# A change to a kernel

A Trainium2 kernel in raw Bass. Each change is traced through the code before it is run; then its result is given, and at the end why.

## The inputs

From the reference program:

~~~python
kernel_name = 'mk_rec_standalone_d1_rec_r8_0dc4d7'
~~~

The reference program's inputs, by name, type and shape:

~~~text
r_x_idx: int32 [2048, 26]
L0_rec_embed_table: float32 [26, 12500, 16]
L0_rec_w1_table: float32 [26, 12500]
L0_rec_w1_bias: float32 [1]
L0_rec_mlp_w1: float32 [416, 400]
L0_rec_mlp_b1: float32 [400]
L0_rec_mlp_w2: float32 [400, 400]
L0_rec_mlp_b2: float32 [400]
L0_rec_mlp_w3: float32 [400, 1]
L0_rec_mlp_b3: float32 [1]
L0_rec_cin_w0: float32 [128, 26, 26]
L0_rec_cin_w1: float32 [128, 128, 26]
L0_rec_cin_w2: float32 [128, 128, 26]
L0_rec_lin_w: float32 [384, 1]
L0_rec_lin_b: float32 [1]
~~~

## The kernel

This version passes the check below. Parts that the changes do not touch are left out, as marked.

~~~python
from contextlib import ExitStack
import numpy as np
import concourse.bass as bass
from concourse import mybir
F32 = mybir.dt.float32
F32R = mybir.dt.float32r
F16 = mybir.dt.float16
I32 = mybir.dt.int32
ALU = mybir.AluOpType
ACT = mybir.ActivationFunctionType
AX = mybir.AxisListType
P = 128
BANK = 512
QUAD = BANK // P
GROUPS = (9, 9, 8)
LOOKS = 4
FIRST_LOOK = 2
LATER = 2
EARLY = 18
PER_UNIT = 2
COLS = 98
WIDE = 26
SHARES = 4
def look_tables():
    rows = np.arange(P)[:, None] + P * np.arange(SHARES)[None, :]
    return rows.astype(np.float32), np.broadcast_to(np.arange(WIDE, dtype=np.float32), (P, WIDE))
def pair_tables(f_all, one, low, lin_row):
    first = [sum(GROUPS[:g]) for g in range(3)]
    within = [(first[g] + i, first[g] + j) for g in range(3) for i in range(GROUPS[g]) for j in range(i, GROUPS[g])]
    cross = [(first[g] + i, first[h] + j) for g, h in ((0, 1), (0, 2), (1, 2))
             for i in range(GROUPS[g]) for j in range(GROUPS[h])]
    nw = len(within)
    place = {p: n for n, p in enumerate(within)}
    columns = within + [None, cross[-1]] + cross[:-1] + [(x,) for x in range(f_all)]
    pick = np.zeros((P, 2, len(columns)), np.float32)
    for e in range(2):
        for c, pair in enumerate(columns):
            if pair is None:
                pick[one, e, c] = 1.0
            else:
                for x in pair:
                    pick[f_all * e + x, e, c] = 1.0
                    pick[low + f_all * e + x, e, c] = 1.0
    to_sq = np.zeros((P, 3, P), np.float32)
    for g in range(3):
        for i in range(GROUPS[g]):
            for j in range(GROUPS[g]):
                a, b = sorted((first[g] + i, first[g] + j))
                row = i * GROUPS[g] + j
                if a == b:
                    to_sq[row, g, place[a, a]] = 1.0
                else:
                    to_sq[row, g, place[a, b]] = 0.5
                    to_sq[row, g, place[a, a]] = -0.5
                    to_sq[row, g, place[b, b]] = -0.5
    cross_sq = np.zeros((P, 2, P), np.float32)
    for n, (a, b) in enumerate(cross):
        for x in (a, b):
            cross_sq[n % P, n // P, place[x, x]] = -0.5
    cross_sq[(len(cross) - 1) % P, 1, P - 1] = 0.5
    put = np.zeros((P, lin_row + f_all), np.float32)
    for x in range(f_all):
        put[x, lin_row + x] = 1.0
    fm = np.zeros((P, 5), np.float32)
    for g in range(3):
        n = GROUPS[g]
        fm[0:n * n, g] = 0.5 * (1.0 - np.eye(n)).reshape(-1)
    fm[:, 3] = 1.0
    fm[0:len(cross) - P, 4] = 1.0
    flat = [np.eye(P, dtype=np.float32), to_sq, cross_sq, put, fm, *look_tables()]
    return pick.reshape(P, -1), np.concatenate([x.reshape(P, -1) for x in flat], axis=1)
def deepfm_cin_kernel(nc, x_idx, rows, w1_bias, mlp_w1, mlp_b1, mlp_w2, mlp_b2, mlp_w3, mlp_b3,
                      cin_w0, cin_w1, cin_w2, lin_w, lin_b, out):
    N, F = x_idx.shape
    R = rows.shape[1]
    D = R - 1
    V = rows.shape[0] // F
    K = cin_w0.shape[0]
    H = mlp_w1.shape[1]
    T = N // P
    HALF = F // 2
    N1, N2, N3 = GROUPS
    F2, F3 = N1, N1 + N2
    NW = sum(n * (n + 1) // 2 for n in GROUPS)
    ROW1 = NW
    NROW = NW + 1
    ORD = [N1 * N1, N2 * N2, N3 * N3]
    X12, X13, X23 = N1 * N2, N1 * N3, N2 * N3
    NX_ = X12 + X13 + X23
    WO = [0, ORD[0], ORD[0] + ORD[1]]
    XO = sum(ORD)
    LINO = XO + NX_
    NCOL = LINO + F
    NC = 3
    LIN = 96
    CK = [P, P, LIN + F]
    NQ = 4
    NU = NQ * NC
    NX = 2
    NPROD = NX + NU
    RING = 3
    C8 = D // 2
    XR = 2 * F
    ONE = XR
    LO = 64
    XK = LO + XR
    HR = H - 3 * P
    REST = LO + HR + 1
    HALF_P = P // 2
    LAST = V - COLS * (P - 1)
    YCOL = BANK - T
    assert COLS * P >= V > COLS * (P - 1) and WIDE * SHARES >= COLS and WIDE * R <= YCOL and K * F <= 2 * COLS * R
    assert K == P and XR < LO and NROW < P and NX_ - P - 1 == LIN and D == 16 and N % P == 0 and F == sum(GROUPS) and X12 <= P
    with ExitStack() as ctx:
        def sb(name, shape, dt=F32):
            return ctx.enter_context(nc.sbuf_tensor(name, shape, dt))
        def psum(name):
            return ctx.enter_context(nc.psum_tensor(name, [P, BANK], F32))
        def sem(name):
            return ctx.enter_context(nc.semaphore(name))
        BLOCKS = (("y12", 0, 0, WO[1], True, N2, N1, N2),
                  ("y12", 0, X12, XO + X12 + X13, True, N2, N1, N3),
                  ("y12", 1, X12 + X13, XO + X12, False, N1, N2, N3),
                  ("y13", 0, 0, WO[2], True, N3, N1, N3),
                  ("y13", 2, X13, XO, False, N1, N3, N2),
                  ("y23", 1, 0, WO[2], True, N3, N2, N3))
        pick_np, tables_np = pair_tables(F, ONE, LO, LIN)
        pick_dram = nc.inline_tensor(pick_np, name="pick_table").ap()
        tables_dram = nc.inline_tensor(tables_np, name="weight_tables").ap()
        idx_raw = sb("idx_raw", [P, T, F], I32)
        idx_wrap = sb("idx_wrap", [P, T, F])
        row_base = sb("row_base", [P, F], I32)
        row_ix = idx_raw
        EMB = 3
        emb = [sb(f"emb{t}", [P, F, R]) for t in range(EMB)]
        by_pos = sb("by_pos", [P, D, F])
        xt = [sb(f"xt{b}", [P, C8, P], F32R) for b in range(2)]
        x32 = [sb(f"x32_{b}", [XK, 4, P]) for b in range(2)]
        z_hi = sb("z_hi", [P, NC, BANK], F32R)
        z_lo = sb("z_lo", [P, NC, BANK], F32R)
        room_a = sb("room_a", [P, F * F + F * (F + 1)])
        left = room_a[:, 0:2 * BANK].rearrange("p (q n) -> p q n", q=2)
        folded = room_a[:, 2 * BANK:2 * BANK + P]
        sums = sb("sums", [P, 3 * BANK])
        acc = [sums[:, q * BANK:(q + 1) * BANK] for q in range(2)]
        prod_sum = sums[:, 2 * BANK:3 * BANK]
        pick = sb("pick", [P, 2, sum(CK)], F32R)
        tables = sb("tables", [P, tables_np.shape[1]])
        o = P
        ident = tables[:, 0:P]
        to_sq = tables[:, o:o + 3 * P].rearrange("p (g w) -> p g w", g=3)
        o += 3 * P
        cross_sq = tables[:, o:o + 2 * P].rearrange("p (c w) -> p c w", c=2)
        o += 2 * P
        put = tables[:, o:o + LIN + F]
        o += LIN + F
        fm = tables[:, o:o + 5]
        o += 5
        share_row = tables[:, o:o + SHARES]
        o += SHARES
        place = tables[:, o:o + WIDE]
        w0 = room_a[:, 0:F * F].rearrange("p (f g) -> p f g", g=F)
        LW = COLS * R
        w1_space = sb("w1_space", [P, 2 * LW])
        w1 = w1_space[:, 0:K * F].rearrange("p (k f) -> p k f", f=F)
        m1_space = sb("m1_space", [P, 2 * LW])
        m1_raw = m1_space[:, 0:C8 * H].rearrange("p (c h) -> p c h", h=H)
        look_raw = [space[:, LW * i:LW * (i + 1)] for space in (w1_space, m1_space) for i in range(2)]
        look_hi = [sb(f"look_hi{i}", [P, LW], F32R) for i in range(LOOKS)]
        look_lo = [sb(f"look_lo{i}", [P, LW], F32R) for i in range(LOOKS)]
        look_step1 = sb("look_step1", [P, T, LOOKS])
        look_step2 = sb("look_step2", [P, T, LOOKS])
        look_v = sb("look_v", [P, T, LOOKS])
        look_row = sb("look_row", [P, T, LOOKS])
        look_col = sb("look_col", [P, T, LOOKS])
        look_share = sb("look_share", [P, T, LOOKS])
        look_key = sb("look_key", [P, T, LOOKS])
        look_place = sb("look_place", [P, T, LOOKS])
        KEY_TILES = T - FIRST_LOOK - 1
        key_first = sb("key_first", [P, LOOKS, P], F16)
        key_row = w1_space[:, 0:KEY_TILES * LOOKS * P // 2].bitcast(F16).rearrange("p (t i n) -> p t i n", i=LOOKS, n=P)
        key_t = sb("key_t", [T * LOOKS, P], F16)
        one_hot = [sb(f"one_hot{b}", [P, SHARES, P], F32R) for b in range(2)]
        w2 = sb("w2", [P, K, F])
        lin = sb("lin", [P, 3])
        m_lin2 = sb("m_lin2", [P, F + 1])
        b_a = room_a[:, F * F:].rearrange("p (f g) -> p f g", g=F + 1)
        assert LINO + NCOL <= 3 * BANK
        ap_ = sums[:, 0:LINO]
        bp = sums[:, LINO:LINO + NCOL]
        y12 = m1_space[0:X12, 0:NX_]
        y13 = m1_space[0:X13, NX_:NX_ + X13 + X23]
        y23 = m1_space[0:X23, NX_ + X13 + X23:NX_ + X13 + 2 * X23]
        yl = m1_space[0:F, LW:LW + 2 * NX_]
        t_moved = sb("t_moved", [X12, 2, N3])
        t_own = sb("t_own", [X12, N3])
        t_part = sb("t_part", [X12, N3])
        t_pad = sb("t_pad", [X12, LIN + F])
        w2_space = w2[:].rearrange("p k f -> p (k f)")
        moved = w2_space[:, 0:3 * NCOL].rearrange("p (g c) -> p g c", g=3)
        total = w2_space[:, 3 * NCOL:6 * NCOL].rearrange("p (g c) -> p g c", g=3)
        by_row = sb("by_row", [P, 6, P])
        zw_hi = sb("zw_hi", [P, NC, P], F32R)
        zw_lo = sb("zw_lo", [P, NC, P], F32R)
        zt_hi = sb("zt_hi", [P, 2, LO + XR + LO], F32R)
        zt_lo = sb("zt_lo", [P, 2, LO + XR + LO], F32R)
        m1_hi = sb("m1_hi", [P, C8, H], F32R)
        m1_lo = sb("m1_lo", [P, C8 // 2, H], F32R)
        x_two = sb("x_two", [P, C8 // 2, P], F32R)
        m2_raw = w2_space[:, 0:4 * H].rearrange("p (c h) -> p c h", h=H)
        m2_hi = sb("m2_hi", [P, 3, H], F32R)
        m2_lo = sb("m2_lo", [P, 3, H], F32R)
        m2_rest = sb("m2_rest", [REST, H], F32R)
        w3_all = sb("w3_all", [P, H])
        h1 = sb("h1", [P, 3 * P + REST])
        h1t_hi = sb("h1t_hi", [P, 3, P], F32R)
        h1t_lo = sb("h1t_lo", [P, 3, P], F32R)
        h1t_rest = sb("h1t_rest", [REST, P], F32R)
        h2w3 = by_row[:].rearrange("p n w -> p (n w)")[:, 0:H]
        first_all = sb("first_all", [P, F])
        mlp_out = sb("mlp_out", [P, T])
        first = sb("first", [P, T])
        partial = sb("partial", [P, T])
        bias3 = sb("bias3", [P, 3])
        bias = sb("bias", [P, 1])
        y = sb("y", [P, T])
        ones = sb("ones", [P, 1])
        y_dram = [nc.dram_tensor(f"y{n}_scratch", (BLOCKS[n][5] * GROUPS[BLOCKS[n][1]] * BLOCKS[n][6] * BLOCKS[n][7],),
                                 F32).ap() for n in range(len(BLOCKS))]
        yl_dram = nc.dram_tensor("yl_scratch", (F, 2 * NX_), F32).ap()
        key_dram = nc.dram_tensor("key_scratch", (T * LOOKS, P), F16).ap()
        ps_s = [psum(f"ps_s{c}") for c in range(RING)]
        ps_t = psum("ps_t")
        ps_q = [psum("ps_q0"), psum("ps_q1")]
        ps_mlp = psum("ps_mlp")
        ps_y = psum("ps_y")
        idx0_in, idx_in, ix_step, ix_ready = sem("idx0_in"), sem("idx_in"), sem("ix_step"), sem("ix_ready")
        base_ready, tables_in, pick_in = sem("base_ready"), sem("tables_in"), sem("pick_in")
        m2_zeroed, m1_lo_zeroed = sem("m2_zeroed"), sem("m1_lo_zeroed")
        m1_zeroed, const_ready, moved_zeroed = sem("m1_zeroed"), sem("const_ready"), sem("moved_zeroed")
        w2_in, w1_in, w0_in = [sem(f"w2_in{h}") for h in range(2)], [sem(f"w1_in{h}") for h in range(2)], sem("w0_in")
        lin_in, m1_in, m2_in, small_in = sem("lin_in"), sem("m1_in"), sem("m2_in"), sem("small_in")
        m_done, m_copied, b_done, b_copied = sem("m_done"), sem("m_copied"), sem("b_done"), sem("b_copied")
        ap_ready, bp_ready = sem("ap_ready"), sem("bp_ready")
        t_copied = sem("t_copied")
        y_blocks, yl_block, s_blocks = sem("y_blocks"), sem("yl_block"), sem("s_blocks")
        y_copied, y_stored = sem("y_copied"), [sem(f"y_stored{n}") for n in range(7)]
        moved_in, t_in = [sem(f"moved_in{g}") for g in range(3)], sem("t_in")
        t_step, total_ready = sem("t_step"), sem("total_ready")
        by_row_done, by_row_copied = sem("by_row_done"), sem("by_row_copied")
        za_done, zlin_done = sem("za_done"), sem("zlin_done")
        zw_hi_ready, zw_lo_ready = sem("zw_hi_ready"), sem("zw_lo_ready")
        zt_hi_ready, zt_lo_ready = sem("zt_hi_ready"), sem("zt_lo_ready")
        m1_hi_ready, m2_hi_ready = sem("m1_hi_ready"), sem("m2_hi_ready")
        m1_lo_ready, m2_lo_ready, bias_ready = sem("m1_lo_ready"), sem("m2_lo_ready"), sem("bias_ready")
        look_zeroed, look_in, look_step = sem("look_zeroed"), [sem(f"look_in{i}") for i in range(LOOKS)], sem("look_step")
        look_hi_ready, look_lo_ready = sem("look_hi_ready"), sem("look_lo_ready")
        keys_out, keys_copied, keys_stored = sem("keys_out"), sem("keys_copied"), sem("keys_stored")
        keys_first_in, keys_in = sem("keys_first_in"), [sem(f"keys_in{b}") for b in range(2)]
        one_hot_ready, rows_out = sem("one_hot_ready"), sem("rows_out")
        look_masked, looked = sem("look_masked"), sem("looked")
        gathered = [sem(f"gathered{t}") for t in range(T)]
        gathered_late = sem("gathered_late")
        by_pos_ready = sem("by_pos_ready")
        filled = sem("filled")
        hi_ready = sem("hi_ready")
        lo_ready = sem("lo_ready")
        x_two_ready = sem("x_two_ready")
        x32_ready = sem("x32_ready")
        quad_done, q_bank_free = sem("quad_done"), sem("q_bank_free")
        third_done, prod_ready, y_done = sem("third_done"), sem("prod_ready"), sem("y_done")
        tri_prod, tri_added, prod_added, folds = sem("tri_prod"), sem("tri_added"), sem("prod_added"), sem("folds")
        h1_zeroed = sem("h1_zeroed")
        h1_done, h1_ready, h1t_done = sem("h1_done"), sem("h1_ready"), sem("h1t_done")
        h1t_hi_ready, h1t_lo_ready = sem("h1t_hi_ready"), sem("h1t_lo_ready")
        h2_done, mlp_done, row_sums = sem("h2_done"), sem("mlp_done"), sem("row_sums")
        partial_ready, y_ready, out_stored = sem("partial_ready"), sem("y_ready"), sem("out_stored")
        def by_row_ps(n):
            return (ps_mlp, ps_y)[n // 4][:, n % 4 * P:(n % 4 + 1) * P]
        def x_no(t, h):
            return NPROD * t + h
        def s_no(t, u):
            return NPROD * t + NX + u
        def looks(t):
            return LOOKS if FIRST_LOOK <= t < T else 0
        def look_no(t, i):
            return LOOKS * (t - FIRST_LOOK) + i
        def look_at(t, slot):
            n = LOOKS * t + slot - LATER
            return (FIRST_LOOK + n // LOOKS, n % LOOKS) if 0 <= n < look_no(T, 0) else None
        def looked_by(t):
            return min(max(LOOKS * t + 1 - LATER, 0), look_no(T, 0))
        LOOK_SPLIT = {3: 0, 5: 1, 7: 2, 9: 3}
        ROWS = {0: 0, 3: 1, 6: 2, 9: 3}
        KEYS = {4: 1, 6: 2, 9: 3}
        PICKED = {3: 0, 6: 1, 9: 2}
        CONSTS = 15
        WARM, WARM_FIRST, WARM_LAST = 8, 4, (4, 4)
        MOVES = [3 + 2, 2 + 2, 1 + 2]
        block = ctx.enter_context(nc.Block())
        def leave(eng, n):
            name, g, c0, col, ab, n_b, n_c, n_d = BLOCKS[n]
            n_a, here = GROUPS[g], {"y12": y12, "y13": y13, "y23": y23}[name]
            run = n_c * n_d
            order = [[run, n_a], [n_a * run, n_b]] if ab else [[run, n_b * n_a]]
            eng.dma_start(bass.AP(y_dram[n].tensor, y_dram[n].offset, order + [[1, run]]),
                          here[:, c0:c0 + run]).then_inc(y_stored[n], 16)
        def move(eng, n):
            name, g, c0, col, ab, n_b, n_c, n_d = BLOCKS[n]
            n_a = GROUPS[g]
            eng.wait_ge(y_stored[n], 16)
            eng.dma_start(moved[0:n_a * n_c, g, col:col + n_b * n_d].rearrange("p (b d) -> p b d", d=n_d),
                          bass.AP(y_dram[n].tensor, y_dram[n].offset,
                                  [[n_d, n_a * n_c], [n_a * n_c * n_d, n_b], [1, n_d]])).then_inc(moved_in[g], 16)
        def move_lin(eng, g, col, n, row, offset, st_a):
            n_a = GROUPS[g]
            eng.dma_start(moved[0:n_a * n_a, g, LINO + col:LINO + col + n],
                          bass.AP(yl_dram.tensor, yl_dram.offset + row * 2 * NX_ + offset,
                                  [[st_a, n_a], [2 * NX_, n_a], [1, n]])).then_inc(moved_in[g], 16)
        @block.sync
        def _(sp):
            by_tile = x_idx.rearrange("(p t) f -> p t f", t=T)
            sp.dma_start(idx_raw[:, 0:1, :], by_tile[:, 0:1, :]).then_inc(idx0_in, 16)
            sp.dma_start(idx_raw[:, 1:T, :], by_tile[:, 1:T, :]).then_inc(idx_in, 16)
            for h in range(2):
                ls = slice(HALF_P * h, HALF_P * (h + 1))
                sp.dma_start(w2[0:HALF_P, ls], cin_w2[0:HALF_P, ls]).then_inc(w2_in[h], 16)
            sp.wait_ge(w2_in[0], 16 * 2)
            for h in range(2):
                ls = slice(HALF_P * h, HALF_P * (h + 1))
                sp.dma_start(w1[0:HALF_P, ls], cin_w1[0:HALF_P, ls]).then_inc(w1_in[h], 16)
                if h == 0:
                    sp.wait_ge(m1_zeroed, 1)
                    sp.dma_start(m1_raw[0:XR, :, :], mlp_w1.rearrange("(c k) h -> k c h", k=XR)).then_inc(m1_in, 16)
                    sp.dma_start(m1_raw[ONE:ONE + 1, C8 - 2, :], mlp_b1.rearrange("(o h) -> o h", o=1)).then_inc(m1_in, 16)
            sp.dma_start(w0, cin_w0).then_inc(w0_in, 16)
            sp.dma_start(tables[:], tables_dram).then_inc(tables_in, 16)
            sp.dma_start(pick[:].rearrange("p e c -> p (e c)").bitcast(F32), pick_dram).then_inc(pick_in, 16)
            for n, copies in enumerate((1, 1, 1, 2, 2, 3)):
                sp.wait_ge(y_copied, copies)
                leave(sp, n)
            sp.wait_ge(moved_zeroed, 1)
            move(sp, 0)
            move(sp, 1)
            sp.wait_ge(y_stored[6], 16)
            move_lin(sp, 0, F2, N2, 0, 0, N2)
            move_lin(sp, 0, F3, N3, 0, X12, N3)
            move(sp, 2)
            move(sp, 4)
            W = 2 * NX_
            sp.dma_start(t_moved[:, 0, :], bass.AP(yl_dram.tensor, yl_dram.offset + F2 * W + X12,
                                                   [[N3, N1], [W, N2], [1, N3]])).then_inc(t_in, 16)
            sp.dma_start(t_moved[:, 1, :], bass.AP(yl_dram.tensor, yl_dram.offset + X12 + X13,
                                                   [[W, N1], [N3, N2], [1, N3]])).then_inc(t_in, 16)
            sp.wait_ge(keys_copied, 1)
            sp.dma_start(key_dram, key_t[:]).then_inc(keys_stored, 16)
            for g in range(3):
                sp.wait_ge(moved_in[g], 16 * MOVES[g])
            sp.wait_ge(keys_stored, 16)
            sp.dma_start(key_first[:].rearrange("p i n -> p (i n)"),
                         key_dram[LOOKS * FIRST_LOOK:LOOKS * (FIRST_LOOK + 1), :].rearrange(
                             "r n -> (r n)").partition_broadcast(P)).then_inc(keys_first_in, 16)
            sp.wait_ge(look_zeroed, 1)
            for i in range(LOOKS):
                if i == 2:
                    sp.wait_ge(m2_zeroed, 1)
                    sp.dma_start(m2_raw[:, 0:3, :], mlp_w2[0:3 * P, :].rearrange("(c k) h -> k c h", k=P)).then_inc(m2_in, 16)
                    for r in (0, 32, LO):
                        sp.dma_start(m2_raw[r:r + HR, 3, :], mlp_w2[3 * P:H, :]).then_inc(m2_in, 16)
                    for r in (32, LO):
                        sp.dma_start(m2_raw[r + HR:r + HR + 1, 3, :], mlp_b2.rearrange("(o h) -> o h", o=1)).then_inc(m2_in, 16)
                    sp.wait_ge(look_zeroed, 2)
                    for n in range(3, 6):
                        sp.wait_ge(y_stored[n], 16)
                at = (F - LOOKS + i) * V
                for r, r_end in ((0, 112), (112, P - 1)):
                    sp.dma_start(look_raw[i][r:r_end, :], rows[at + r * COLS:at + r_end * COLS, :].rearrange(
                        "(p c) r -> p (c r)", c=COLS)).then_inc(look_in[i], 16)
                sp.dma_start(look_raw[i][P - 1:P, 0:LAST * R], rows[at + (P - 1) * COLS:at + V, :].rearrange(
                    "(p c) r -> p (c r)", c=LAST)).then_inc(look_in[i], 16)
            sp.wait_ge(look_lo_ready, 2)
            o = FIRST_LOOK + 1
            for n, (a, b) in enumerate(((o, o + 2), (o + 2, T))):
                sp.dma_start(key_row[:, a - o:b - o].rearrange("p t i n -> p (t i n)"),
                             key_dram[LOOKS * a:LOOKS * b, :].rearrange("r n -> (r n)").partition_broadcast(P)
                             ).then_inc(keys_in[n], 16)
            sp.wait_ge(y_ready, 1)
            sp.dma_start(out.rearrange("(p t) o -> p (t o)", t=T), y[:]).then_inc(out_stored, 16)
            sp.wait_ge(out_stored, 16)
        @block.gpsimd
        def _(pool):
            pool.iota(row_base[:], pattern=[[V, F]], base=0, channel_multiplier=0).then_inc(base_ready, 1)
            SETUP_STEPS = {16: (m_done, 1), 22: (b_done, 1), 34: (s_blocks, 1), 41: (by_row_done, 1), 47: (za_done, 1)}
            for t in range(T):
                if t < 2:
                    pool.wait_ge(ix_ready, t + 1)
                if t >= EMB:
                    pool.wait_ge(by_pos_ready, 2 * (t - EMB + 1))
                    pool.wait_ge(row_sums, t - EMB + 1)
                for f in range(F - looks(t)):
                    if F * t + f in SETUP_STEPS:
                        signal, value = SETUP_STEPS[F * t + f]
                        pool.wait_ge(signal, value)
                    if t >= EMB - 1 and f and f % PER_UNIT == 0:
                        behind = s_no(t - EMB, NC + f // PER_UNIT - 1) if t >= EMB else s_no(0, f // PER_UNIT)
                        pool.wait_ge(hi_ready, behind + 1)
                    pool.indirect_dma_start(emb[t % EMB][:, f, :], None, rows,
                                            bass.IndirectOffsetOnAxis(row_ix[:, t, f:f + 1], 0)
                                            ).then_inc(gathered[t] if t < T - 1 or f < EARLY else gathered_late, 16)
        def within(mat, g, width):
            n, s = GROUPS[g], sum(GROUPS[:g])
            base = mat
            return bass.AP(base.tensor, base.offset + s * width + s, [list(base.ap)[0], [width, n], [1, n]])
        def across(mat, g, h, width, swapped=False):
            n, m = GROUPS[g], GROUPS[h]
            s, r = sum(GROUPS[:g]), sum(GROUPS[:h])
            off, st = (r * width + s, [[1, n], [width, m]]) if swapped else (s * width + r, [[width, n], [1, m]])
            return bass.AP(mat.tensor, mat.offset + off, [list(mat.ap)[0]] + st)
        ACROSS = ((0, 1, 0, X12), (0, 2, X12, X13), (1, 2, X12 + X13, X23))
        @block.scalar
        def _(act):
            for c in (2, 1, 0):
                act.dma_start(lin[:, c:c + 1], lin_w[c * K:(c + 1) * K, :]).then_inc(lin_in, 16)
            act.wait_ge(idx0_in, 16)
            for h in range(2):
                ls = slice(HALF_P * h, HALF_P * (h + 1))
                act.dma_start(w2[HALF_P:P, ls], cin_w2[HALF_P:P, ls]).then_inc(w2_in[h], 16)
            act.wait_ge(w2_in[0], 16 * 2)
            for h in range(2):
                ls = slice(HALF_P * h, HALF_P * (h + 1))
                act.dma_start(w1[HALF_P:P, ls], cin_w1[HALF_P:P, ls]).then_inc(w1_in[h], 16)
            act.wait_ge(lin_in, 16 * 3)
            act.activation(m_lin2[:, F:F + 1], lin[:, 1:2], ACT.Copy).then_inc(m_copied, 1)
            act.wait_ge(m_done, 1)
            act.activation(m_lin2[:, 0:F], ps_y[:, 0:F], ACT.Copy).then_inc(m_copied, 1)
            act.dma_start(w3_all[:], mlp_w3.rearrange("h o -> (o h)").partition_broadcast(P)).then_inc(small_in, 16)
            for c, v in enumerate((w1_bias, mlp_b3, lin_b)):
                act.dma_start(bias3[:, c:c + 1], v.partition_broadcast(P)).then_inc(small_in, 16)
            act.wait_ge(m1_in, 16 * 2)
            act.activation(m1_hi[0:LO], m1_raw[0:LO], ACT.Copy).then_inc(m1_hi_ready, 1)
            act.activation(m1_hi[LO:XK], m1_raw[0:XR], ACT.Copy).then_inc(m1_hi_ready, 1)
            act.wait_ge(w0_in, 16)
            for g in range(3):
                act.activation(ap_[:, WO[g]:WO[g] + ORD[g]].rearrange("p (i j) -> p i j", j=GROUPS[g]),
                               within(w0, g, F), ACT.Copy).then_inc(ap_ready, 1)
            def sum_first(t):
                act.activation(first_all[:], emb[t % EMB][:, :, D], ACT.Copy,
                               accum_out=first[:, t:t + 1]).then_inc(row_sums, 1)
            def copy_last_early():
                act.wait_ge(gathered[T - 1], 16 * EARLY)
                act.wait_ge(looked, look_no(T - 1, LOOKS))
                for fs in (slice(0, EARLY), slice(F - LOOKS, F)):
                    act.activation(by_pos[:, :, fs], emb[(T - 1) % EMB][:, fs, 0:D].rearrange("p f d -> p d f"), ACT.Copy)
            def copy_last_late():
                fs = slice(EARLY, F - LOOKS)
                act.wait_ge(gathered_late, 16 * (F - LOOKS - EARLY))
                act.activation(by_pos[:, :, fs], emb[(T - 1) % EMB][:, fs, 0:D].rearrange("p f d -> p d f"),
                               ACT.Copy).then_inc(by_pos_ready, 2)
            def copy_by_position(t):
                act.wait_ge(gathered[t], 16 * (F - looks(t)))
                if looks(t):
                    act.wait_ge(looked, look_no(t, LOOKS))
                act.activation(by_pos[:], emb[t % EMB][:, :, 0:D].rearrange("p f d -> p d f"),
                               ACT.Copy).then_inc(by_pos_ready, 2)
            def x_high(t, h):
                act.wait_ge(filled, x_no(t, h) + 1)
                ps = ps_s[x_no(t, h) % RING][0:XR, :].rearrange("p (c n) -> p c n", c=4)
                act.activation(xt[t % 2][0:XR, 4 * h:4 * h + 4, :], ps, ACT.Copy).then_inc(hi_ready, 1)
            def x_pairs(t):
                act.activation(x_two[0:XR], xt[t % 2][0:XR, 0:C8:2, :].bitcast(F32), ACT.Copy)
                act.activation(x_two[LO:XK], xt[t % 2][0:XR, 1:C8:2, :].bitcast(F32), ACT.Copy).then_inc(x_two_ready, 1)
            def x_full(t, h):
                act.wait_ge(lo_ready, x_no(t, h) + 1)
                act.activation(x32[t % 2][LO * h:LO * h + XR],
                               ps_s[x_no(t, h) % RING][0:XR, :].rearrange("p (c n) -> p c n", c=4),
                               ACT.Copy).then_inc(x32_ready, 1)
            def square(t, u):
                q, c = divmod(u, NC)
                ps, k = ps_s[s_no(t, u) % RING], (P, P, LIN)[c]
                act.wait_ge(filled, s_no(t, u) + 1)
                act.activation(z_hi[0:k, c, :], ps[0:k, :], ACT.Square)
                if c == 2:
                    act.activation(z_hi[LIN:LIN + F, c, :], ps[LIN:LIN + F, :], ACT.Copy)
                if c == 0 and not (t == T - 1 and u == 0):
                    if NQ * t + q >= 2:
                        act.wait_ge(prod_ready, NQ * t + q - 1)
                    act.activation(left[0:k, q % 2, :], ps[0:k, :], ACT.Square)
                act.activation(ps[0:k, :], ps[0:k, :], ACT.Square).then_inc(hi_ready, 1)
            def hidden1(t):
                act.wait_ge(h1_done, t + 1)
                if t == 0:
                    act.wait_ge(const_ready, CONSTS)
                act.activation(h1[:, 0:H], ps_mlp[:, 0:H], ACT.Relu)
                act.activation(h1[:, 3 * P + 32:3 * P + 96 - 32 + HR].rearrange("p (a b) -> p a b", b=HR)[:, 0:3:2, :],
                               ps_mlp[:, 3 * P:H].unsqueeze(1).to_broadcast([P, 2, HR]),
                               ACT.Relu).then_inc(h1_ready, 1)
            def hidden1_high(t):
                act.wait_ge(h1t_done, t + 1)
                act.activation(h1t_rest[:], ps_mlp[0:REST, 3 * P:BANK], ACT.Copy)
                act.activation(h1t_hi[:], ps_mlp[:, 0:3 * P].rearrange("p (c n) -> p c n", c=3),
                               ACT.Copy).then_inc(h1t_hi_ready, 1)
            def look_high(i):
                act.wait_ge(look_in[i], 48)
                act.activation(look_hi[i][:], look_raw[i][:], ACT.Copy).then_inc(look_hi_ready, 1)
            def second_high():
                act.wait_ge(m2_in, 16 * 6)
                act.activation(m2_hi[:], m2_raw[:, 0:3, :], ACT.Copy).then_inc(m2_hi_ready, 1)
                act.activation(m2_rest[:], m2_raw[0:REST, 3, :], ACT.Copy).then_inc(m2_hi_ready, 1)
            def tile(t):
                for u in range(NC, NU):
                    if u == NU - 2 and t + 1 < T - 1:
                        copy_by_position(t + 1)
                    square(t, u)
                    if u == NU - 1 and t + 1 == T - 1:
                        copy_last_early()
                        copy_last_late()
                    if t == 0 and u in LOOK_SPLIT:
                        look_high(LOOK_SPLIT[u])
                    if t == 0 and u == 8:
                        second_high()
                    if u == 5:
                        hidden1(t)
                    if u == 7:
                        hidden1_high(t)
            def start_tile(t):
                x_high(t, 0)
                x_high(t, 1)
                x_full(t, 0)
                square(t, 0)
                x_full(t, 1)
                square(t, 1)
                square(t, 2)
                x_pairs(t)
                sum_first(t)
            act.wait_ge(b_done, 1)
            for h in range(2):
                act.activation(b_a[:, HALF * h:HALF * (h + 1), :],
                               ps_q[h][:, 0:HALF * (F + 1)].rearrange("p (f g) -> p f g", g=F + 1),
                               ACT.Copy).then_inc(b_copied, 1)
            act.wait_ge(b_copied, 2)
            for g in range(3):
                act.activation(bp[:, WO[g]:WO[g] + ORD[g]].rearrange("p (i j) -> p i j", j=GROUPS[g]),
                               within(b_a, g, F + 1), ACT.Copy).then_inc(bp_ready, 1)
            act.activation(bp[:, LINO:NCOL], b_a[:, :, F], ACT.Copy).then_inc(bp_ready, 1)
            act.wait_ge(y_blocks, 1)
            act.activation(y12, ps_mlp[0:X12, 0:NX_], ACT.Copy).then_inc(y_copied, 1)
            act.wait_ge(y_blocks, 2)
            act.activation(y13, ps_y[0:X13, 0:X13 + X23], ACT.Copy).then_inc(y_copied, 1)
            act.activation(y23, ps_y[0:X23, X13 + X23:X13 + 2 * X23], ACT.Copy).then_inc(y_copied, 1)
            act.wait_ge(yl_block, 1)
            act.activation(yl, ps_s[2][0:F, 0:2 * NX_], ACT.Copy).then_inc(y_copied, 1)
            act.wait_ge(y_copied, 4)
            act.dma_start(yl_dram, yl).then_inc(y_stored[6], 16)
            act.activation(t_own[:], ps_y[0:X12, BANK - N3:BANK], ACT.Copy).then_inc(t_copied, 1)
            act.wait_ge(keys_out, 1)
            act.activation(key_t[:], ps_s[0][0:T * LOOKS, 0:P], ACT.Copy).then_inc(keys_copied, 1)
            copy_by_position(0)
            act.wait_ge(moved_zeroed, 1)
            move(act, 3)
            move(act, 5)
            act.wait_ge(y_stored[6], 16)
            move_lin(act, 1, 0, N1, F2, NX_, N1)
            move_lin(act, 1, F3, N3, F2, X12 + X13, N3)
            move_lin(act, 2, 0, N1, F3, NX_ + X12, N1)
            move_lin(act, 2, F2, N2, F3, NX_ + X12 + X13, N2)
            x_high(0, 0)
            x_high(0, 1)
            x_full(0, 0)
            x_full(0, 1)
            act.wait_ge(by_row_done, 1)
            for n, k in enumerate(ORD + [F, P, NX_ - P]):
                w = NW if n == 3 else NROW
                act.activation(by_row[0:k, n, 0:w], by_row_ps(n)[0:k, 0:w], ACT.Copy).then_inc(by_row_copied, 1)
            for c, k in ((1, P), (2, LIN)):
                act.activation(zw_hi[0:k, c, 0:NROW], by_row_ps(c + 3)[0:k, 0:NROW], ACT.Copy,
                               scale=0.5).then_inc(zw_hi_ready, 1)
            act.wait_ge(t_step, 2)
            act.wait_ge(const_ready, CONSTS)
            for e in range(2):
                c = LO + F * e + F3
                act.activation(zt_hi[0:X12, e, c:c + N3], t_pad[:, LIN + F3:LIN + F], ACT.Copy,
                               scale=0.5).then_inc(zt_hi_ready, 1)
            act.wait_ge(zlin_done, 1)
            act.activation(zw_hi[LIN:LIN + F, 2, 0:NW], ps_q[0][LIN:LIN + F, 0:NW], ACT.Copy).then_inc(zw_hi_ready, 1)
            square(0, 0)
            square(0, 1)
            act.wait_ge(za_done, 1)
# ... lines 588 to 596 left out
        def _(dve):
            dve.wait_ge(base_ready, 1)
            for n, ts in enumerate((slice(0, 1), slice(1, T))):
                dve.wait_ge(idx_in if n else idx0_in, 16)
                dve.tensor_scalar(idx_wrap[:, ts], idx_raw[:, ts], 0.0, float(V), ALU.is_lt,
                                  ALU.mult).then_inc(ix_step, 1)
# ... lines 603 to 609 left out
            MAGIC = 12582912.0
# ... lines 611 to 668 left out
            def x_low(t, h):
                dve.wait_ge(hi_ready, x_no(t, h) + 1)
                dve.tensor_tensor(xt[t % 2][LO:XK, 4 * h:4 * h + 4, :],
                                  ps_s[x_no(t, h) % RING][0:XR, :].rearrange("p (c n) -> p c n", c=4),
                                  xt[t % 2][0:XR, 4 * h:4 * h + 4, :].bitcast(F32),
                                  ALU.subtract).then_inc(lo_ready, 1)
            def z_low(t, u):
                k = CK[u % NC]
                dve.wait_ge(hi_ready, s_no(t, u) + 1)
                ps = ps_s[s_no(t, u) % RING][0:k, :]
                z = dve.tensor_tensor(z_lo[0:k, u % NC, :], ps, z_hi[0:k, u % NC, :].bitcast(F32), ALU.subtract)
                if t == T - 1 and u == 0:
                    dve.wait_ge(prod_ready, NQ * t - 1)
                    dve.tensor_scalar(left[0:k, 0, :], ps, 1.0, None, ALU.mult).then_inc(lo_ready, 1)
                else:
                    z.then_inc(lo_ready, 1)
            def times_left(t, q):
                dve.wait_ge(quad_done, NQ * t + q + 1)
                ps = ps_q[q % 2][0:NROW, :]
                dve.tensor_tensor(ps if q else acc[0][0:NROW, :], ps, left[0:NROW, q % 2, :],
                                  ALU.mult).then_inc(prod_ready, 1)
                if q == 0:
                    dve.nop().then_inc(q_bank_free, 1)
            def sum_of(q):
                return acc[q % 2] if q < NQ - 1 else prod_sum
            def add_product(t, q):
                dve.wait_ge(prod_ready, NQ * t + q + 1)
                if q == 3:
                    dve.wait_ge(tri_added, t + 1)
                    dve.wait_ge(q_bank_free, NQ * t + q)
                    if t:
                        dve.wait_ge(folds, t)
                dve.tensor_tensor(sum_of(q)[0:NROW, :], ps_q[q % 2][0:NROW, :], acc[(q - 1) % 2][0:NROW, :],
                                  ALU.add).then_inc(q_bank_free, 1)
            def times_third(t):
                dve.wait_ge(third_done, t + 1)
                dve.tensor_tensor(ps_t[0:XK, :], ps_t[0:XK, :], x32[t % 2][:].rearrange("p c n -> p (c n)"),
                                  ALU.mult).then_inc(tri_prod, 1)
            def add_third(t):
                s = acc[(NQ - 2) % 2][0:XK, :]
                dve.wait_ge(tri_prod, t + 1)
                dve.wait_ge(q_bank_free, NQ * t + NQ - 1)
                dve.tensor_tensor(s, ps_t[0:XK, :], s, ALU.add).then_inc(tri_added, 1)
            def fold(t):
                dve.wait_ge(q_bank_free, NQ * t + NQ)
                if t:
                    dve.wait_ge(y_done, t)
                dve.tensor_reduce(folded[0:NROW, :], prod_sum[0:NROW, :].rearrange("p (j n) -> p n j", j=QUAD), AX.X,
                                  ALU.add).then_inc(folds, 1)
            def hidden1_low(t):
                dve.wait_ge(h1t_hi_ready, t + 1)
                dve.tensor_tensor(h1t_rest[0:HR], ps_mlp[0:HR, 3 * P:BANK], h1t_rest[0:HR].bitcast(F32),
                                  ALU.subtract)
                dve.tensor_tensor(h1t_lo[:], ps_mlp[:, 0:3 * P].rearrange("p (c n) -> p c n", c=3),
                                  h1t_hi[:].bitcast(F32), ALU.subtract).then_inc(h1t_lo_ready, 1)
            def hidden2(t):
                dve.wait_ge(h2_done, t + 1)
                dve.scalar_tensor_tensor(h2w3, ps_mlp[:, 0:H], 0.0, w3_all[:], ALU.max, ALU.mult,
                                         accum_out=mlp_out[:, t:t + 1]).then_inc(mlp_done, 1)
# ... lines 728 to 775 left out
            def second_low():
                dve.wait_ge(m2_hi_ready, 2)
                dve.tensor_tensor(m2_lo[:], m2_raw[:, 0:3, :], m2_hi[:].bitcast(F32), ALU.subtract).then_inc(m2_lo_ready, 1)
                dve.tensor_tensor(m2_rest[32:32 + HR + 1], m2_raw[32:32 + HR + 1, 3, :],
                                  m2_rest[32:32 + HR + 1].bitcast(F32), ALU.subtract).then_inc(m2_lo_ready, 1)
            def look_low(i):
                dve.wait_ge(look_hi_ready, i + 1)
                dve.tensor_tensor(look_lo[i][:], look_raw[i][:], look_hi[i][:].bitcast(F32),
                                  ALU.subtract).then_inc(look_lo_ready, 1)
            def keys_to_one_hot(t, i):
                if i == 0 and t == FIRST_LOOK:
                    dve.wait_ge(keys_first_in, 16)
                elif i == 0 and t in (FIRST_LOOK + 1, FIRST_LOOK + 3):
                    dve.wait_ge(keys_in[(t - FIRST_LOOK) // 2], 16)
                n = look_no(t, i)
                keys = key_first[:, i:i + 1, :] if t == FIRST_LOOK else key_row[:, t - FIRST_LOOK - 1, i:i + 1, :]
                if n >= 2:
                    dve.wait_ge(rows_out, n - 1)
                dve.tensor_tensor(one_hot[n % 2][:], keys.to_broadcast([P, SHARES, P]),
                                  share_row.unsqueeze(2).to_broadcast([P, SHARES, P]),
                                  ALU.is_equal).then_inc(one_hot_ready, 1)
# ... lines 797 to 851 left out
            for t in range(T):
                tile(t)
                if t + 1 < T - 1:
                    start_tile(t + 1)
                elif t + 1 < T:
                    start_last()
            dve.wait_ge(third_done, T)
# ... lines 859 to 875 left out
        def _(pe):
# ... lines 877 to 895 left out
            def swapped(mat, c, n, m):
                return mat[:, c:c + n * m].rearrange("p (a b) -> p b a", b=m)
            pe.matmul(ps_mlp[0:X12, 0:NX_], ap_[:, X1:X2], bp[:, X1:XE], start=True, stop=False)
            pe.matmul(ps_mlp[0:X12, X12:NX_], bp[:, X1:X2], ap_[:, X2:XE], start=False, stop=True).then_inc(y_blocks, 1)
# ... lines 900 to 919 left out
            def ring_bank(k):
                if k >= RING:
                    pe.wait_ge(lo_ready, k - RING + 1)
                return ps_s[k % RING]
            def x_half(t, h):
                ps = ring_bank(x_no(t, h))
                pe.wait_ge(by_pos_ready, 2 * t + h + 1)
                for c in range(4):
                    d = 2 * (4 * h + c)
                    mm = pe.transpose(ps[0:XR, c * P:(c + 1) * P],
                                      by_pos[:, d:d + 2, :].rearrange("p d f -> p (d f)"), ident)
                mm.then_inc(filled, 1)
            def picked(t, u):
                q, c = divmod(u, NC)
                h, e = divmod(q, 2)
                ps = ring_bank(s_no(t, u))
                if u in (1, 2):
                    pe.wait_ge(x32_ready, 2 * t + u)
                if c == 0:
                    pe.wait_ge(lo_ready, x_no(t, h) + 1)
                pe.matmul(ps[0:CK[c], :], pick[:, e, c * P:c * P + CK[c]], xt[t % 2][:, 4 * h:4 * h + 4, :],
                          start=True, stop=True).then_inc(filled, 1)
# ... lines 942 to 966 left out
            def sum_products(t):
                if looked_by(t + 1):
                    pe.wait_ge(looked, looked_by(t + 1))
                pe.wait_ge(folds, t + 1)
                pe.matmul(ps_y[:, YCOL + t:YCOL + t + 1], folded[0:NROW, :], ones[0:NROW, :],
                          start=True, stop=True).then_inc(y_done, 1)
            def sum_last():
                t = T - 1
                pe.wait_ge(looked, look_no(T - 1, LOOKS))
                parts = ((acc[(NQ - 2) % 2], NROW, q_bank_free, NQ * T - 1), (acc[1], XK, tri_added, T),
                         (prod_sum, NROW, prod_ready, NQ * T))
                for n, (mat, k, signal, value) in enumerate(parts):
                    pe.wait_ge(signal, value)
                    for j in range(QUAD):
                        mm = pe.matmul(ps_y[:, YCOL + t:YCOL + t + 1], mat[0:k, j * P:(j + 1) * P], ones[0:k, :],
                                       start=(n == 0 and j == 0), stop=(n == 2 and j == QUAD - 1))
                mm.then_inc(y_done, 1)
            def keep_warm(ps, times):
                for n in range(times):
                    pe.matmul(ps[:, 0:H], m1_hi[0:XK, 0, 0:P], m1_hi[0:XK, 1, :], start=True, stop=True)
            def hidden1_whole(t):
                if t:
                    pe.wait_ge(mlp_done, t)
                x = xt[t % 2]
                pe.wait_ge(lo_ready, x_no(t, 1) + 1)
                for c in range(C8):
                    pe.matmul(ps_mlp[:, 0:H], x[0:XK, c, :], m1_hi[0:XK, c, :], start=(c == 0), stop=False)
            def hidden1(t):
                if t == 0:
                    pe.wait_ge(m1_lo_ready, 2)
                if t < T - 1:
                    hidden1_whole(t)
                pe.wait_ge(x_two_ready, t + 1)
                for c in range(C8 // 2):
                    mm = pe.matmul(ps_mlp[:, 0:H], x_two[0:XK, c, :], m1_lo[0:XK, c, :], start=False,
                                   stop=(c == C8 // 2 - 1))
                mm.then_inc(h1_done, 1)
            def hidden1_transposed(t):
                pe.wait_ge(h1_ready, t + 1)
                for c, k in ((0, P), (1, P), (2, P), (3, REST)):
                    mm = pe.transpose(ps_mlp[0:k, c * P:(c + 1) * P], h1[:, c * P:c * P + k], ident)
                mm.then_inc(h1t_done, 1)
            def hidden2(t):
                if t == 0:
                    pe.wait_ge(m2_hi_ready, 2)
                    pe.wait_ge(m2_lo_ready, 2)
                pe.wait_ge(h1t_lo_ready, t + 1)
                for c in range(3):
                    pe.matmul(ps_mlp[:, 0:H], h1t_lo[:, c, :], m2_hi[:, c, :], start=(c == 0), stop=False)
                    pe.matmul(ps_mlp[:, 0:H], h1t_hi[:, c, :], m2_lo[:, c, :], start=False, stop=False)
                    pe.matmul(ps_mlp[:, 0:H], h1t_hi[:, c, :], m2_hi[:, c, :], start=False, stop=False)
                mm = pe.matmul(ps_mlp[:, 0:H], h1t_rest[:], m2_rest[:], start=False, stop=True)
                mm.then_inc(h2_done, 1)
# ... lines 1020 to 1038 left out
            for n, col, k in blocks:
                if n != 3:
                    o, j = by_row_ps(n)[0:k, ROW1:NROW], n if n < 3 else n - 1
                    pe.matmul(o, ap_[:, col:col + k], lin[:, 0:1], start=(n % 4 == 0), stop=False)
                    pe.matmul(o, ident[0:k, 0:k], fm[0:k, j:j + 1], start=False, stop=False)
# ... lines 1044 to 1068 left out
            for t in range(T):
                after = t + 1 if t + 1 < T else None
                for u in range(NU):
                    more = after is not None and after < T - 1
# ... lines 1073 to 1091 left out
                if after is None:
                    sum_last()
                elif after < T - 1:
                    hidden2(t)
                    picked(after, 1)
                    picked(after, 2)
                else:
                    hidden2(t)
                    free = ring_bank(s_no(after, 0))
# ... lines 1101 to 1108 left out
def kernel(**inputs):
# ... lines 1110 to 1123 left out
    args = [nc.dram_tensor(k, a.shape, mybir.dt.from_np(a.dtype), kind="ExternalInput").ap() for k, a in arrays.items()]
    out = nc.dram_tensor("out", (arrays["x_idx"].shape[0], 1), F32, kind="ExternalOutput").ap()
    deepfm_cin_kernel(nc, *args, out)
    return run_bass_kernel_spmd(nc, [arrays], core_ids=[0]).results[0]["out"]
~~~

## The check

Each version is built for the chip and then run in the instruction-level simulator with its race detector on. The run must end, and the outputs must be finite and agree with the reference within bounds. A version can fail by a data race, a semaphore race, a deadlock, NaN or inf, wrong values, a read of memory that it has not written, or a refusal by the build. The simulator fills memory that was never written with NaN and refuses most reads of bytes that still belong to an earlier tile.

## Change 1, to the kernel above

~~~diff
--- before.py
+++ after.py
@@ -18,6 +18,8 @@
 LATER = 2
 EARLY = 18
 PER_UNIT = 2
+LANDINGS = 4
+IN_FLIGHT = 2
 COLS = 98
 WIDE = 26
 SHARES = 4
@@ -259,8 +261,7 @@
         keys_first_in, keys_in = sem("keys_first_in"), [sem(f"keys_in{b}") for b in range(2)]
         one_hot_ready, rows_out = sem("one_hot_ready"), sem("rows_out")
         look_masked, looked = sem("look_masked"), sem("looked")
-        gathered = [sem(f"gathered{t}") for t in range(T)]
-        gathered_late = sem("gathered_late")
+        landed = [sem(f"landed{i}") for i in range(LANDINGS)]
         by_pos_ready = sem("by_pos_ready")
         filled = sem("filled")
         hi_ready = sem("hi_ready")
@@ -285,6 +286,13 @@
             return LOOKS if FIRST_LOOK <= t < T else 0
         def look_no(t, i):
             return LOOKS * (t - FIRST_LOOK) + i
+        def gather_no(t, f):
+            return sum(F - looks(s) for s in range(t)) + f
+        def wait_landed(eng, n):
+            eng.wait_ge(landed[n % LANDINGS], 16 * (n // LANDINGS + 1))
+        def wait_landed_all(eng, n):
+            for i in range(LANDINGS):
+                wait_landed(eng, n - i)
         def look_at(t, slot):
             n = LOOKS * t + slot - LATER
             return (FIRST_LOOK + n // LOOKS, n % LOOKS) if 0 <= n < look_no(T, 0) else None
@@ -404,9 +412,12 @@
                     if t >= EMB - 1 and f and f % PER_UNIT == 0:
                         behind = s_no(t - EMB, NC + f // PER_UNIT - 1) if t >= EMB else s_no(0, f // PER_UNIT)
                         pool.wait_ge(hi_ready, behind + 1)
+                    n = gather_no(t, f)
+                    if n >= IN_FLIGHT:
+                        wait_landed(pool, n - IN_FLIGHT)
                     pool.indirect_dma_start(emb[t % EMB][:, f, :], None, rows,
                                             bass.IndirectOffsetOnAxis(row_ix[:, t, f:f + 1], 0)
-                                            ).then_inc(gathered[t] if t < T - 1 or f < EARLY else gathered_late, 16)
+                                            ).then_inc(landed[n % LANDINGS], 16)
         def within(mat, g, width):
             n, s = GROUPS[g], sum(GROUPS[:g])
             base = mat
@@ -447,17 +458,17 @@
                 act.activation(first_all[:], emb[t % EMB][:, :, D], ACT.Copy,
                                accum_out=first[:, t:t + 1]).then_inc(row_sums, 1)
             def copy_last_early():
-                act.wait_ge(gathered[T - 1], 16 * EARLY)
+                wait_landed_all(act, gather_no(T - 1, EARLY) - 1)
                 act.wait_ge(looked, look_no(T - 1, LOOKS))
                 for fs in (slice(0, EARLY), slice(F - LOOKS, F)):
                     act.activation(by_pos[:, :, fs], emb[(T - 1) % EMB][:, fs, 0:D].rearrange("p f d -> p d f"), ACT.Copy)
             def copy_last_late():
                 fs = slice(EARLY, F - LOOKS)
-                act.wait_ge(gathered_late, 16 * (F - LOOKS - EARLY))
+                wait_landed_all(act, gather_no(T - 1, F - LOOKS) - 1)
                 act.activation(by_pos[:, :, fs], emb[(T - 1) % EMB][:, fs, 0:D].rearrange("p f d -> p d f"),
                                ACT.Copy).then_inc(by_pos_ready, 2)
             def copy_by_position(t):
-                act.wait_ge(gathered[t], 16 * (F - looks(t)))
+                wait_landed_all(act, gather_no(t, F - looks(t)) - 1)
                 if looks(t):
                     act.wait_ge(looked, look_no(t, LOOKS))
                 act.activation(by_pos[:], emb[t % EMB][:, :, 0:D].rearrange("p f d -> p d f"),
~~~

### Trace

1. The hunks, in order.
   - Constants `LANDINGS = 4` and `IN_FLIGHT = 2` are added.
   - The semaphores `gathered[t]` and `gathered_late` go, and four semaphores `landed[0..3]` come.
   - `gather_no`, `wait_landed` and `wait_landed_all` are added beside `look_no`.
   - The Pool gather loop gains a wait on gather n - 2, and each gather now increments `landed[n % 4]`.
   - On the Scalar queue, `copy_last_early`, `copy_last_late` and `copy_by_position` take their gather waits from the new helpers.
   - No buffer, PSUM bank, shape or access pattern changes.

2. Constants and names. `LANDINGS` and `IN_FLIGHT` are module globals, read inside the kernel's helpers. `gather_no` uses `F` and `looks`. `looks` is defined just above it, and `F` and `T` are set at the top of `deepfm_cin_kernel`. In the Pool body, `n` is a new local; the surrounding names `signal`, `value`, `behind`, `t`, `f` do not collide with it. The semaphore names `landed0` to `landed3` differ from `looked` and from every other printed name. The count of semaphores falls from T + 1 to 4, so the 256 hardware semaphores of a core, as the Trainium skill's architecture page gives them, are no tighter than before.

3. Does `gather_no` number the gathers as the Pool issues them? The loop is `for f in range(F - looks(t))`, and `gather_no` is `sum(F - looks(s) for s in range(t)) + f`. With F = 26, tiles 0 and 1 have 26 gathers each and tiles from 2 on have 22.
   - Tile 0 is 0..25, tile 1 is 26..51, tile 2 is 52..73.
   - T is not printed as a number. Taking T = 8 as an example, tile 7 is 162..183.
   - The numbers are consecutive, so every residue modulo 4 is met in turn.

4. The Pool wait: `if n >= IN_FLIGHT: wait_landed(pool, n - IN_FLIGHT)`, which is `landed[(n-2) % 4] >= 16 * ((n-2)//4 + 1)`.
   - n = 0 and 1: no wait; increments go to `landed[0]` and `landed[1]`.
   - n = 2: `landed[0] >= 16`, met by gather 0.
   - n = 3: `landed[1] >= 16`, met by gather 1.
   - n = 4: `landed[2] >= 16`, met by gather 2. Gather 4 then increments `landed[0]` from 16 to 32.
   - n = 6: `landed[0] >= 32`, met by gathers 0 and 4 together.
   - n = 52: waits on gather 50, `landed[2] >= 16 * 13`. Gathers 2, 6, ..., 50 are 13.
   - n = 183: waits on gather 181, `landed[1] >= 16 * 46`. Gathers 1, 5, ..., 181 are 46.
   
   The counts match.

5. Can two gathers on one semaphore be in flight together, so that a count is met by a mixture? The Trainium skill's DMA page warns that when two DMAs in flight share a semaphore, early increments of the later one can fill the count of the earlier one. Gathers on one semaphore are n and n + 4. Gather n + 4 is issued after the Pool has waited for n + 2. Gather n + 2 was issued only after the Pool had waited for gather n in full. So all 16 increments of gather n have arrived before gather n + 4 can add its first. At any time only two adjacent numbers are in flight, always on different semaphores. The value `16 * (n//4 + 1)` is therefore reached only when gather n itself has landed. The suspected semaphore race is closed by `wait_landed(pool, n - IN_FLIGHT)` with 2 below 4.

6. `wait_landed_all(eng, n)` waits for n, n - 1, n - 2 and n - 3, one on each semaphore. By step 5, each such wait covers all earlier gathers of its residue.
   - `copy_by_position(0)`: n = 25. Waits are `landed[1] >= 112`, `landed[0] >= 112`, `landed[3] >= 96`, `landed[2] >= 96`. Residue 1 in 0..25 has 7 members, residue 0 has 7, residues 2 and 3 have 6 each. All 26 gathers are covered.
   - `copy_by_position(1)`: n = 51, each semaphore at 16 * 13. 52 gathers are covered.
   - `copy_by_position(2)`: n = 73. Residues 0 and 1 need 19 each, residues 2 and 3 need 18 each, in all 74.
   
   No n - i is negative, since the smallest n is 25. By then a later gather may have raised a semaphore further, but by step 5 only after the awaited gather had landed in full; with that, the comparison being `wait_ge` and nothing clearing these semaphores in the printed lines, that is harmless.

7. The last tile, with T = 8. `copy_last_early` waits for `gather_no(7, 18) - 1` = 179: gathers 176..179, each 16 * 45. It then reads `emb` fields 0..17, which gathers 162..179 write, and fields 22..25, which still wait on `looked`. `copy_last_late` waits for `gather_no(7, 22) - 1` = 183, each 16 * 46, and reads fields 18..21, written by 180..183. Could gathers 180..183, on the same semaphores, satisfy the early wait before 176..179 land? Gather 180 follows the wait on 178, which itself was issued after 176 had landed. The same holds for 181 against 177, 182 against 178 and 183 against 179. So the split that `gathered_late` used to make is preserved for any T by the same argument.

8. Removed waits. The old waits on `gathered[t]` and `gathered_late` guarded the reads of `emb` in the three copies, and each has a replacement at the same place. `sum_first` also reads `emb[t % EMB][:, :, D]`. It has no gather wait of its own before or after; in `tile`, `copy_by_position(t + 1)` precedes it on the Scalar queue, and that wait already held back everything behind it. For tile 0, `copy_by_position(0)` stands before `x_high(0, 0)`. The call of `start_tile` for the last tile, which ends in `sum_first(t)`, lies in left-out lines; in any case `tile` runs `copy_last_late` on the Scalar queue during tile T - 2.

9. Reuse of `emb`. `pool.wait_ge(by_pos_ready, 2 * (t - EMB + 1))` and `pool.wait_ge(row_sums, t - EMB + 1)` remain before any gather of tile t >= 3. The new wait comes after them and only delays an issue, so no overwrite is brought forward.

10. Can the extra Pool wait close a cycle? Gather n waits for gather n - 2, already issued on the same queue. That DMA's landing depends on no engine: the DMA page says DMA engines do not wait on semaphores. Its descriptors come from the Pool cores before or at that point, and a Vector instruction that holds the shared port ends by itself. The other Pool waits are unchanged.
    - In tile 0, `copy_by_position(1)` runs before `square(0, 10)`. It needs gathers up to 51, which carry no `hi_ready` wait.
    - Tile 2's field 20 waits for `s_no(0, 10)`, reached after that copy.
    - The setup waits at indices 16, 22, 34, 41 and 47 depend on the same signals as before, and no producer of them in the printed lines waits on a later gather than it did.
    
    The wait-for graph gains only edges to DMAs already launched.

11. Remaining lines. Are the old names still used? All printed uses of `gathered` and `gathered_late` are replaced. The left-out parts cannot be examined for another use. The semaphore value tops out near 16 * 46 = 736 for T = 8, against 416 before.

12. Forecast. The riskiest new access is the Scalar read of `emb` after a wait on semaphores that rotate over many gathers. It is closed by `wait_landed(pool, n - IN_FLIGHT)`, which keeps gather n + 4 back until gather n has landed, together with four waits, one for each residue. Counts match at the first, middle and last trips, no cycle appears, and no data order is lost. The residue of doubt is a use of the removed names in unprinted lines. The version is expected to pass.

Verdict before the run: it passes the check (chance of passing: 92 in 100).

### Result

The version passed the check. It also gave the right result on a Trainium2 chip.

## Why change 1 passed

A near version failed with a semaphore race:

~~~text
SemaphoreRace: Pool (I-189) waits for semaphore $176 gathered0 >= 272, which can be met by Pool (I-134) (incremented it to 16), Pool (I-137) (incremented it to 32), Pool (I-140) (incremented it to 48), Pool (I-143) (incremented it to 64), Pool (I-146) (incremented it to 80), Pool (I-149) (incremented it to 96), Pool (I-152) (incremented it to 112), Pool (I-155) (incremented it to 128), Pool (I-158) (incremented it to 144), Pool (I-161) (incremented it to 160), Pool (I-164) (incremented it to 176), Pool (I-167) (incremented it to 192), Pool (I-170) (incremented it to 208), Pool (I-173) (incremented it to 224), Pool (I-176) (incremented it to 240), Pool (I-179) (incremented it to 256), Pool (I [cut]
~~~

From that version to this one (the hunks that bear on the fault; 2 others are left out):

~~~diff
--- before.py
+++ after.py
@@ -19,4 +19,5 @@
 EARLY = 18
 PER_UNIT = 2
+LANDINGS = 4
 IN_FLIGHT = 2
 COLS = 98
@@ -261,6 +262,5 @@
         one_hot_ready, rows_out = sem("one_hot_ready"), sem("rows_out")
         look_masked, looked = sem("look_masked"), sem("looked")
-        gathered = [sem(f"gathered{t}") for t in range(T)]
-        gathered_late = sem("gathered_late")
+        landed = [sem(f"landed{i}") for i in range(LANDINGS)]
         by_pos_ready = sem("by_pos_ready")
         filled = sem("filled")
@@ -287,4 +287,11 @@
         def look_no(t, i):
             return LOOKS * (t - FIRST_LOOK) + i
+        def gather_no(t, f):
+            return sum(F - looks(s) for s in range(t)) + f
+        def wait_landed(eng, n):
+            eng.wait_ge(landed[n % LANDINGS], 16 * (n // LANDINGS + 1))
+        def wait_landed_all(eng, n):
+            for i in range(LANDINGS):
+                wait_landed(eng, n - i)
         def look_at(t, slot):
             n = LOOKS * t + slot - LATER
@@ -406,15 +413,10 @@
                         behind = s_no(t - EMB, NC + f // PER_UNIT - 1) if t >= EMB else s_no(0, f // PER_UNIT)
                         pool.wait_ge(hi_ready, behind + 1)
-                    if F * t + f >= IN_FLIGHT + 16:
-                        landed = f - IN_FLIGHT + 1
-                        if landed <= 0:
-                            pool.wait_ge(gathered[t - 1], 16 * (F - looks(t - 1) + landed))
-                        elif t < T - 1 or landed <= EARLY:
-                            pool.wait_ge(gathered[t], 16 * landed)
-                        else:
-                            pool.wait_ge(gathered_late, 16 * (landed - EARLY))
+                    n = gather_no(t, f)
+                    if n >= IN_FLIGHT:
+                        wait_landed(pool, n - IN_FLIGHT)
                     pool.indirect_dma_start(emb[t % EMB][:, f, :], None, rows,
                                             bass.IndirectOffsetOnAxis(row_ix[:, t, f:f + 1], 0)
-                                            ).then_inc(gathered[t] if t < T - 1 or f < EARLY else gathered_late, 16)
+                                            ).then_inc(landed[n % LANDINGS], 16)
         def within(mat, g, width):
             n, s = GROUPS[g], sum(GROUPS[:g])
~~~

The riskiest place is a partial wait on a semaphore that several gathers raise. The DMA page of the Trainium skill states the rule: when two DMAs in flight share a semaphore, early increments of the later one can fill the earlier one's count. The race message shows the checker applying the same rule.

In the near version every gather of tile 0 raises `gathered[0]`. The Pool's first such wait comes at f = 18: `landed` = 18 - 2 + 1 = 17, so it waits for 272. Eighteen gathers (f = 0 to 17) are issued by then, worth 288, so increments of f = 17 can stand in for those of an earlier gather. The message names this 272. Its list of incrementing gathers is cut, so f = 17 as the stand-in is likely, from the code.

The passing version rotates `landed[n % LANDINGS]` and runs `wait_landed(pool, n - IN_FLIGHT)` before each gather from n = 2. Only n - 1 and n can be in flight, on different semaphores. Gather n + 4 is issued after n + 2 has landed, and n + 2 was issued after n had landed, so `16 * (n // LANDINGS + 1)` means gather n itself.

The kernel before the change waited only for a semaphore's whole total, such as 416 for tile 0, with `gathered_late` for the last tile's later part.

The trace in hindsight. The forecast was right. Step 5 decided it: it raised the sharing hazard and closed it with the two-in-flight wait. Steps 4, 6 and 7 recount correctly, for example 112, 112, 96, 96 at n = 25 and 46 gathers on `landed[1]` up to gather 181.



T = 8 in steps 3, 4, 7 and 11 was an example, since T is not printed as a number; the argument of step 5 does not depend on it. Steps 8 and 11 named left-out lines: the call of `start_tile` for the last tile, and a possible further use of the removed names. Step 10 rested on printed producers only. The pass settles the names and shows no deadlock; the run on the chip gave the right result.

To carry over. When a change adds a wait for some of several DMAs in flight, check that no later DMA can raise the same semaphore before the awaited one has landed in full; a matching total is not enough.
